# Two-layer transformer stack: table-coded FFN, causal attention and mixture of experts

A Trainium2 kernel in raw Bass, and a series of changes to it. Each change is traced through the code, then its result is given.

The kernel keeps four batches of 512 tokens in `X` in SBUF and runs the six entries of `PHASES` over them, each inside its own block with one program per engine. For each batch the layer norm runs on the vector and Pool engines, the tensor engine transposes `XN` into banks 0 and 1, and the scalar and vector engines split the result into `XH` and `XL` for matmuls in several passes. The FFN and MoE phases pipeline `up`, the nonlinearity, the split into high and low parts and `down` over double-buffered banks and tiles, and an epilogue copies banks 6 and 7 to `YS`, transposes them back and adds them to `X`. The attention phases make the tensor and scalar engines walk one list, `core`, of score, exponential, value and output entries. Inside a block the engines are ordered by hand-counted semaphores, many of which start at `ONE` so that `ring` can express a slot's reuse.

## The inputs

The reference program's inputs, by name, type and shape:

~~~text
L0_attn_x: float32 [4, 512, 256]
L0_attn_Wqkv: float32 [768, 256]
L0_attn_b_qkv: float32 [768]
L0_attn_Wout: float32 [256, 256]
L0_attn_b_out: float32 [256]
L0_ffn_lut: float32 [16]
L0_ffn_gate_idx: int32 [688, 256]
L0_ffn_up_idx: int32 [688, 256]
L0_ffn_down_idx: int32 [256, 688]
L1_attn_Wq: float32 [256, 256]
L1_attn_Wk: float32 [256, 64]
L1_attn_Wv: float32 [256, 64]
L1_attn_Wproj: float32 [256, 256]
L1_ffn_shared_w1: float32 [2, 256, 176]
L1_ffn_shared_b1: float32 [2, 176]
L1_ffn_shared_w2: float32 [2, 176, 256]
L1_ffn_shared_b2: float32 [2, 256]
L1_ffn_routed_w1: float32 [16, 256, 176]
L1_ffn_routed_b1: float32 [16, 176]
L1_ffn_routed_w2: float32 [16, 176, 256]
L1_ffn_routed_b2: float32 [16, 256]
L1_ffn_centroids: float32 [16, 256]
L1_ffn_bias: float32 [16]
~~~

## The kernel

This version passes the check below. Parts that the changes do not touch are left out, as marked.

~~~python
from contextlib import ExitStack
import numpy as np
import concourse.bass as bass
from concourse import mybir
F32 = mybir.dt.float32
F32R = mybir.dt.float32r
BF16 = mybir.dt.bfloat16
I32 = mybir.dt.int32
ACT = mybir.ActivationFunctionType
ALU = mybir.AluOpType
AX = mybir.AxisListType
P = 128
BATCHES = 4
SEQ = 512
D = 256
DH = D // P
TT = SEQ // P
TILES = BATCHES * TT
EPS = 1e-5
HEADS = 16
HD = D // HEADS
KV = 4
FF = 688
FT = -(-FF // P)
FW = [min(P, FF - P * m) for m in range(FT)]
LUT = 16
NS, NR, EF, TOPK = 2, 16, 176, 4
RT = NR * EF // P
ST = -(-NS * EF // P)
MT = RT + ST
MW = [P] * RT + [min(P, NS * EF - P * m) for m in range(ST)]
MORDER = list(range(RT, MT)) + list(range(RT))
PAD = -1.0e30
ONE = 1
PHASES = ["ffn", "attn0", "ffn", "moe", "attn1", "moe"]
ATT_SEMS = ("load", "w_hi", "w_lo", "const", "cast", "zero", "proj", "rope", "sum", "hi", "lo", "v", "v_ready",
            "place_q", "qz", "place_k", "kz", "s", "smax", "mt", "mrow", "row", "st", "exp", "pv", "pv_copied",
            "sums", "recip", "recip_wide", "spread",
            "ctx", "ctx_hi", "ctx_lo", "o", "x", "bias")
def hi_lo(x):
    u = np.asarray(x, np.float32)
    m, e = np.frexp(u.astype(np.float64))
    hi = np.ldexp(np.round(m * 4096) / 4096, e).astype(np.float32)
    return hi, (u - hi).astype(np.float32)
def constants():
    c = {}
    c["c_ident"] = np.eye(P, dtype=np.float32)
    q = np.arange(P)
    c["c_mask"] = np.where(q[None, :] > q[:, None], np.float32(PAD), np.float32(0))
    c["c_maskT"] = c["c_mask"].T.copy()
    unit = np.arange(NR * EF) // EF
    sel = (unit[None, :] == np.arange(NR)[:, None]).astype(np.float32)
    sel = np.concatenate([sel, sel])
    c["c_sel"] = sel
# ... lines 55 to 78 left out
    c["c_cos"] = np.tile(np.cos(ang), (P // HD, 1)).astype(np.float32)
    sign = np.where(np.arange(HD) < HD // 2, np.float32(-1), np.float32(1))[:, None]
    c["c_sin"] = np.tile(sign * np.sin(ang), (P // HD, 1)).astype(np.float32)
    return c
def kernel_program(nc, t, out):
    with ExitStack() as top:
        def sb(ctx, name, shape, dt=F32):
            return ctx.enter_context(nc.sbuf_tensor(name, shape, dt))
        def sem(name):
            return top.enter_context(nc.semaphore(name))
        PS = top.enter_context(nc.psum_tensor("PS", [P, 8, 512], F32))
        X = sb(top, "X", [P, TILES, D])
        XN = sb(top, "XN", [P, 2, TT, D])
        XH = sb(top, "XH", [P, 2, DH, SEQ], F32R)
        XL = sb(top, "XL", [P, 2, DH, SEQ], F32R)
        LST = sb(top, "LST", [P, TT, 6])
        LTMP = sb(top, "LTMP", [P, 5, TT])
        LMEAN = sb(top, "LMEAN", [P, TT])
        LVE = sb(top, "LVE", [P, TT])
        LRS = sb(top, "LRS", [P, TT])
        MHALF = sb(top, "MHALF", [P, TT])
        IDENT = sb(top, "IDENT", [P, P])
        YS = sb(top, "YS", [P, DH, SEQ])
# ... lines 102 to 116 left out
        def ln_stats_dve(dve, b, g):
# ... lines 118 to 125 left out
            dve.tensor_tensor(LTMP[:, 3, :], LTMP[:, 0, :], LTMP[:, 0, :], ALU.mult).then_inc(ln_parts, 1)
            dve.tensor_scalar(LMEAN[:], LTMP[:, 2, :], 0.5, None, ALU.mult).then_inc(ln_parts, 1)
            dve.wait_ge(ln_parts, g * 6 + 5)
            dve.scalar_tensor_tensor(out=LTMP[:, 4, :], in0=LTMP[:, 3, :], scalar=float(D // 4), in1=LTMP[:, 1, :],
# ... lines 130 to 135 left out
        def ln_norm_dve(dve, b, g, par):
            dve.wait_ge(ln_rstd, g + 1)
            for j in range(TT):
                dve.tensor_scalar(XN[:, par, j, :], X[:, bass.ds(b * TT + j, 1), :], LMEAN[:, j:j + 1],
                                  LRS[:, j:j + 1], ALU.subtract, ALU.mult).then_inc(xn_ready, 1)
        def ln_transpose_pe(pe, g, par, banks):
            pe.wait_ge(xn_ready, g * TT + TT)
            for f in range(DH):
                for j in range(TT):
                    mm = pe.transpose(PS[:, banks[f], j * P:(j + 1) * P],
                                      XN[:, par, j, f * P:(f + 1) * P], IDENT[:])
                mm.then_inc(xt_done, 1)
        def ln_hi_act(act, g, par, banks):
            for f in range(DH):
                act.wait_ge(xt_done, g * DH + f + 1)
                act.activation(XH[:, par, f, :], PS[:, banks[f], :], ACT.Copy).then_inc(xh_ready, 1)
        def ln_lo_dve(dve, g, par, banks):
            for f in range(DH):
                dve.wait_ge(xh_ready, g * DH + f + 1)
                dve.tensor_tensor(XL[:, par, f, :], PS[:, banks[f], :], XH[:, par, f, :].bitcast(F32),
                                  ALU.subtract).then_inc(xl_ready, 1)
# ... lines 157 to 169 left out
        with nc.Block() as block:
            @block.sync
            def _(sp):
                for q in (a0["row"], a1["row"]):
                    sp.sem_inc(q, ONE)
                sp.dma_start(IDENT[:], t["c_ident"]).then_inc(ins, 16)
                for b in range(BATCHES):
                    sp.dma_start(X[:, b * TT:(b + 1) * TT, :],
                                 t["L0_attn_x"][b].rearrange("(j p) d -> p j d", p=P)).then_inc(ins, 16)
            @block.gpsimd
            def _(pool):
                for q in (fs["hl"], ms["hl"], a0["ctx_lo"], a1["ctx_lo"]):
                    pool.sem_inc(q, ONE)
                pool.memset(MHALF[:], -0.5).then_inc(ready, 1)
                pool.wait_ge(ready, 1)
                ln_rstd_pool(pool, 0)
            @block.vector
            def _(dve):
                for q in (x_updated, fs["h"], ms["h"], a0["smax"], a0["x"], a1["smax"], a1["x"]):
                    dve.sem_inc(q, ONE)
                dve.wait_ge(ins, 16 * (1 + BATCHES))
                ln_stats_dve(dve, 0, 0)
                ln_norm_dve(dve, 0, 0, 0)
                ln_lo_dve(dve, 0, 0, (0, 1))
            @block.tensor
            def _(pe):
                for q in (y_done, fs["h_used"], ms["h_used"], a0["pv"], a1["pv"]):
                    pe.sem_inc(q, ONE)
                pe.wait_ge(ins, 16 * (1 + BATCHES))
                ln_transpose_pe(pe, 0, 0, (0, 1))
            @block.scalar
            def _(act):
                for q in (y_copied, fs["silu"], ms["relu"], a0["exp"], a1["exp"], a0["pv_copied"], a1["pv_copied"]):
                    act.sem_inc(q, ONE)
                ln_hi_act(act, 0, 0, (0, 1))
        def ring(s, n, k, depth):
            return ONE + s * n + max(k - depth + 1, 0)
        def next_batch(i, u):
            return 2 * i + 1 if u == 0 else 2 - 2 * i
        def epilogue_copy_act(act, e, bias):
            act.wait_ge(y_done, ONE + e * DH + 1)
            if bias is None:
                act.activation(YS[:, 0, :], PS[:, 6, :], ACT.Copy).then_inc(y_copied, 1)
            else:
                act.activation(YS[:, 0, :], PS[:, 6, :], ACT.Identity, bias=bias[:, 0:1]).then_inc(y_copied, 1)
        def epilogue_copy_dve(dve, e, bias):
            dve.wait_ge(y_done, ONE + e * DH + 2)
            if bias is None:
                dve.tensor_copy(YS[:, 1, :], PS[:, 7, :]).then_inc(y_copied, 1)
            else:
                dve.tensor_scalar(YS[:, 1, :], PS[:, 7, :], bias[:, 1:2], None, ALU.add).then_inc(y_copied, 1)
        def epilogue_transpose_pe(pe, e, g, follows=True):
            pe.wait_ge(y_copied, ONE + e * DH + DH)
# ... lines 223 to 230 left out
        def epilogue_add_dve(dve, e, b):
            for jj in range(2):
                dve.wait_ge(yt_done, e * 2 + jj + 1)
                xs = X[:, bass.ds(b * TT + 2 * jj, 2), :]
                dve.scalar_tensor_tensor(out=xs, in0=PS[:, jj, :].rearrange("p (j d) -> p j d", j=2), scalar=0.5,
                                         in1=xs, op0=ALU.mult, op1=ALU.add).then_inc(x_updated, 1)
        def ffn_weights(keep):
            WG = sb(keep, "WGU", [P, 2, 2, DH, FF], F32R)
            WD = sb(keep, "WD", [P, 2, FT, D], F32R)
            with ExitStack() as ctx:
                LB = sb(ctx, "LUTB", [P, LUT])
                DG = sb(ctx, "DIAG", [P, LUT, P])
                DHL = sb(ctx, "DIAGHL", [P, LUT, 2, P], F32R)
                IX = sb(ctx, "IDX", [P, 2, FT, D], I32)
                IXD = sb(ctx, "IDXD", [P, DH, FF], I32)
                MK = sb(ctx, "MASKS", [P, 2, LUT, D], F32R)
# ... lines 247 to 257 left out
                    def _(sp):
                        sp.dma_start(LB[:], t["L0_ffn_lut"].partition_broadcast(P)).then_inc(fs["idx"], 16)
                        full = (FT - 1) * P
                        for gu, name in enumerate(("L0_ffn_gate_idx", "L0_ffn_up_idx")):
                            sp.dma_start(IX[:, gu, 0:FT - 1, :],
                                         t[name][0:full, :].rearrange("(o p) d -> p o d", p=P)).then_inc(fs["idx"], 16)
                            sp.dma_start(IX[0:FF - full, gu, FT - 1, :], t[name][full:FF, :]).then_inc(fs["idx"], 16)
                        sp.dma_start(IXD[:], t["L0_ffn_down_idx"].rearrange("(h p) f -> p h f", p=P)).then_inc(fs["idx"], 16)
                    @block.vector
                    def _(dve):
                        dve.wait_ge(fs["idx"], 96)
                        for k in range(LUT):
                            dve.tensor_scalar(DG[:, k, :], IDENT[:], LB[:, k:k + 1], None,
                                              ALU.mult).then_inc(fs["diag"], 1)
                        dve.wait_ge(fs["diag"], LUT)
                        dve.tensor_copy(DHL[:, :, 0, :], DG[:]).then_inc(fs["diag_hi"], 1)
                        dve.wait_ge(fs["diag_hi"], 1)
                        dve.tensor_tensor(DHL[:, :, 1, :], DG[:], DHL[:, :, 0, :].bitcast(F32),
                                          ALU.subtract).then_inc(fs["diag_lo"], 1)
                        for n, (kind, a, c) in enumerate(units):
                            if n >= 2:
                                dve.wait_ge(fs["sums"], 2 * (n - 1))
                            if kind == "gu":
                                rows, w = FW[c], D
                                src = IX[0:rows, a, c, :]
                            else:
                                rows, w = P, min(2 * P, FF - c * P)
                                src = IXD[:, a, c * P:c * P + w]
                            for k in range(LUT):
                                last = dve.tensor_scalar(MK[0:rows, n % 2, k, 0:w], src, float(k), None, ALU.is_equal)
                            last.then_inc(fs["masks"], 1)
                    @block.tensor
                    def _(pe):
                        pe.wait_ge(fs["diag_lo"], 1)
                        for n, (kind, a, c) in enumerate(units):
                            rows = FW[c] if kind == "gu" else P
                            pe.wait_ge(fs["masks"], n + 1)
                            for i, (cols, w, orows, _) in enumerate(sums(n)):
                                q = 2 * n + i
                                if q >= 4:
                                    pe.wait_ge(fs["sums_used"], q - 3)
                                dst = PS[0:orows, 2 + q % 4, 0:2 * w].rearrange("p (a n) -> p a n", a=2)
                                for k in range(LUT):
                                    mm = pe.matmul(dst, MK[0:rows, n % 2, k, cols], DHL[0:rows, k, :, 0:w],
                                                   start=k == 0, stop=k == LUT - 1)
                                mm.then_inc(fs["sums"], 1)
                    @block.scalar
                    def _(act):
                        for n in range(len(units)):
                            for i, (cols, w, orows, dst) in enumerate(sums(n)):
                                q = 2 * n + i
                                act.wait_ge(fs["sums"], q + 1)
                                act.activation(dst, PS[0:orows, 2 + q % 4, 0:2 * w].rearrange("p (a n) -> p a n", a=2),
                                               ACT.Copy).then_inc(fs["sums_used"], 1)
            return WG, WD
        def ffn_phase(phase, occ, WG, WD, e0):
            with ExitStack() as ctx:
                SG = sb(ctx, f"SG{phase}", [P, 2, SEQ])
                HF = sb(ctx, f"HF{phase}", [P, 2, SEQ])
                HH = sb(ctx, f"HH{phase}", [P, 2, SEQ], F32R)
                HL = sb(ctx, f"HL{phase}", [P, 2, SEQ], F32R)
                block = ctx.enter_context(nc.Block())
                def steps(eng):
                    with eng.Fori(0, BATCHES // 2) as i:
# ... lines 322 to 325 left out
                def _(pe):
                    for i, u, b, s, e, g in steps(pe):
                        def up(m):
                            w = FW[m]
                            for gu, (done, freed) in enumerate((("gate", "silu"), ("up", "h"))):
                                pe.wait_ge(fs[freed], ring(s, FT, m, 2))
                                dst = PS[0:w, 2 + 2 * gu + m % 2, :]
                                cols = slice(m * P, m * P + w)
                                for f in range(DH):
                                    mm = three_passes(pe, dst, WG[:, gu, 0, f, cols], WG[:, gu, 1, f, cols],
                                                      XH[:, u, f, :], XL[:, u, f, :], f == 0, f == DH - 1)
                                mm.then_inc(fs[done], 1)
                        def down(m):
                            w = FW[m]
                            pe.wait_ge(fs["hl"], ONE + s * FT + m + 1)
                            for f in range(DH):
                                cols = slice(f * P, (f + 1) * P)
                                mm = three_passes(pe, PS[:, 6 + f, :], WD[0:w, 0, m, cols], WD[0:w, 1, m, cols],
                                                  HH[0:w, m % 2, :], HL[0:w, m % 2, :], m == 0, m == FT - 1)
                                if m == FT - 1:
                                    mm.then_inc(y_done, 1)
                            mm.then_inc(fs["h_used"], 1) if m < FT - 1 else None
                        pe.wait_ge(xl_ready, g * DH + DH)
                        pe.wait_ge(y_copied, ONE + e * DH)
                        for m in range(FT):
                            up(m)
                            if m >= 1:
                                down(m - 1)
                        pe.wait_ge(x_updated, ONE + e * 2)
                        ln_transpose_pe(pe, g + 1, 1 - u, (0, 1))
                        down(FT - 1)
                        epilogue_transpose_pe(pe, e, g)
                @block.scalar
                def _(act):
                    for i, u, b, s, e, g in steps(act):
                        def silu(m):
                            act.wait_ge(fs["gate"], s * FT + m + 1)
                            act.wait_ge(fs["h"], ring(s, FT, m, 2))
                            act.activation(SG[0:FW[m], m % 2, :], PS[0:FW[m], 2 + m % 2, :],
                                           ACT.Silu).then_inc(fs["silu"], 1)
                        def hi(m):
                            act.wait_ge(fs["h"], ONE + s * FT + m + 1)
                            if m >= 2:
                                act.wait_ge(fs["h_used"], ONE + s * (FT - 1) + m - 1)
                            else:
                                act.wait_ge(y_done, ONE + e * DH)
                            act.activation(HH[0:FW[m], m % 2, :], HF[0:FW[m], m % 2, :], ACT.Copy).then_inc(fs["hh"], 1)
                        for m in range(FT):
                            silu(m)
                            if m >= 1:
                                hi(m - 1)
                        hi(FT - 1)
                        ln_hi_act(act, g + 1, 1 - u, (0, 1))
                        epilogue_copy_act(act, e, None)
                @block.vector
                def _(dve):
                    for i, u, b, s, e, g in steps(dve):
                        nb = next_batch(i, u)
                        for m in range(FT):
                            w = FW[m]
                            dve.wait_ge(fs["silu"], ONE + s * FT + m + 1)
                            dve.wait_ge(fs["up"], s * FT + m + 1)
                            dve.wait_ge(fs["hl"], ring(s, FT, m, 2))
                            dve.tensor_tensor(HF[0:w, m % 2, :], SG[0:w, m % 2, :], PS[0:w, 4 + m % 2, :],
                                              ALU.mult).then_inc(fs["h"], 1)
                            if m == 0:
                                ln_stats_dve(dve, nb, g + 1)
                            if m == 1:
                                ln_norm_dve(dve, nb, g + 1, 1 - u)
                        ln_lo_dve(dve, g + 1, 1 - u, (0, 1))
                        epilogue_copy_dve(dve, e, None)
                        epilogue_add_dve(dve, e, b)
                @block.gpsimd
                def _(pool):
                    for i, u, b, s, e, g in steps(pool):
                        for m in range(FT):
                            w = FW[m]
                            pool.wait_ge(fs["hh"], s * FT + m + 1)
                            pool.tensor_tensor(HL[0:w, m % 2, :], HF[0:w, m % 2, :], HH[0:w, m % 2, :].bitcast(F32),
                                               ALU.subtract).then_inc(fs["hl"], 1)
                            if m == 0:
                                ln_rstd_pool(pool, g + 1)
        def moe_phase(phase, occ, e0):
            with ExitStack() as ctx:
                def mb(name, shape, dt=F32):
                    return sb(ctx, f"{name}_{phase}", shape, dt)
                RING = 4
                WRAW = mb("WRAW", [P, RING, DH * P + D])
                W = mb("W", [P, MT, 2, DH * P + D], F32R)
                B1 = mb("B1", [P, MT])
                SEL = mb("SEL", [P, RT, P], F32R)
# ... lines 417 to 419 left out
                BS = mb("BS", [P, DH])
                CR = mb("CR", [P, DH, NR])
                CT = mb("CT", [P, 2, DH, NR], F32R)
                RB = mb("RB", [P, NR])
                SC = mb("SC", [P, TT, NR + 8])
                V8 = mb("V8", [P, TT, 8])
                MR = mb("MR", [P, TT, NR + 8])
                GK = mb("GK", [P, TT, NR])
                GS = mb("GS", [P, 3, TT])
                G2 = mb("G2", [P, TT, P], F32R)
                GT = mb("GT", [P, 2, SEQ], F32R)
                HR = mb("HR", [P, 2, SEQ])
                HF = mb("HFM", [P, 2, SEQ])
                HH = mb("HHM", [P, 2, SEQ], F32R)
                HL = mb("HLM", [P, 2, SEQ], F32R)
                block = ctx.enter_context(nc.Block())
                LAG = 2
                STEPS = [(b, b % 2, 4 * occ + b, e0 + b, 4 * phase + b) for b in range(BATCHES)]
                LAST = 4 * len(PHASES) - 1
                CONST = 5 * 16
                @block.sync
                def _(sp):
                    for k in range(MT):
                        if k >= RING:
                            sp.wait_ge(ms["w_lo"], occ * MT + k - RING + 1)
                        sp.dma_start(WRAW[:, k % RING, :], t["m_w"][k]).then_inc(ms[f"raw{k % RING}"], 16)
# ... lines 446 to 449 left out
                def _(act):
# ... lines 451 to 460 left out
                    def split_hi(k):
                        m = MORDER[k]
                        act.wait_ge(ms[f"raw{k % RING}"], raw_loads(k))
                        act.activation(W[:, m, 0, :], WRAW[:, k % RING, :], ACT.Copy).then_inc(ms["w_hi"], 1)
                    for b, par, s, e, g in STEPS:
                        def relu(k):
                            m, w = MORDER[k], MW[MORDER[k]]
                            act.wait_ge(ms["hid"], s * MT + k + 1)
                            if m >= RT:
                                act.wait_ge(ms["hl"], ring(s, MT, k, 2))
                                dst = HF
                            else:
                                act.wait_ge(ms["h"], ring(s, RT, k - ST, 2))
                                dst = HR
                            act.activation(dst[0:w, k % 2, :], PS[0:w, 2 + k % 2, :], ACT.Relu,
                                           bias=B1[0:w, m:m + 1]).then_inc(ms["relu"], 1)
                        def hi(k):
                            m, w = MORDER[k], MW[MORDER[k]]
                            if m >= RT:
                                act.wait_ge(ms["relu"], ONE + s * MT + k + 1)
                            else:
                                act.wait_ge(ms["h"], ONE + s * RT + k - ST + 1)
                            if k >= 2:
                                act.wait_ge(ms["h_used"], ring(s, MT - 1, k, 2))
                            else:
                                act.wait_ge(y_done, ONE + e * DH)
                            act.activation(HH[0:w, k % 2, :], HF[0:w, k % 2, :], ACT.Copy).then_inc(ms["hh"], 1)
                        if b == 0:
                            split_hi(0)
                            act.wait_ge(ms["const"], occ * CONST + CONST)
                            act.activation(CT[:, 0, :, :], CR[:], ACT.Copy).then_inc(ms["ct_hi"], 1)
                            split_hi(1)
                            act.activation(B2[:, 0, :], B2R[:], ACT.Copy).then_inc(ms["b2_hi"], 1)
                        for k in range(MT):
                            if b == 0 and k + 2 < MT:
                                split_hi(k + 2)
                            if k == 1 and b == 0:
                                router(s)
                            relu(k)
                            if k >= 1:
                                hi(k - 1)
                            if k == ST and b == 0:
                                gates_in(s)
                            if k == 13 and g < LAST:
# ... lines 505 to 512 left out
                def _(pool):
                    pool.wait_ge(ms["zero"], 3 * occ + 3)
                    pool.dma_start(SEL[0:2 * NR, :, :].rearrange("p m c -> p (m c)"), t["c_sel"]).then_inc(ms["sel"], 16)
                    for b, par, s, e, g in STEPS:
                        def split_lo(k):
                            m = MORDER[k]
                            pool.wait_ge(ms["w_hi"], occ * MT + k + 1)
                            pool.tensor_tensor(W[:, m, 1, :], WRAW[:, k % RING, :], W[:, m, 0, :].bitcast(F32),
                                               ALU.subtract).then_inc(ms["w_lo"], 1)
                        if b == 0:
                            split_lo(0)
                            split_lo(1)
                        for k in range(MT):
                            w = MW[MORDER[k]]
                            if b == 0 and k + 2 < MT:
                                split_lo(k + 2)
                            pool.wait_ge(ms["hh"], s * MT + k + 1)
                            pool.tensor_tensor(HL[0:w, k % 2, :], HF[0:w, k % 2, :], HH[0:w, k % 2, :].bitcast(F32),
                                               ALU.subtract).then_inc(ms["hl"], 1)
                            if k == 5 and g < LAST:
                                ln_rstd_pool(pool, g + 1)
                @block.vector
                def _(dve):
# ... lines 536 to 539 left out
                    dve.wait_ge(ms["const"], CONST * (occ + 1))
                    dve.tensor_tensor(BS[:], BS2[:, 0, :], BS2[:, 1, :], ALU.add).then_inc(ms["bs_sum"], 1)
                    dve.wait_ge(ms["b2_hi"], occ + 1)
                    dve.tensor_tensor(B2[:, 1, :], B2R[:], B2[:, 0, :].bitcast(F32), ALU.subtract).then_inc(ms["b2_lo"], 1)
# ... lines 544 to 560 left out
                    def gate_values(r):
# ... lines 562 to 569 left out
                        link(dve.tensor_reduce(GS[:, 0, :], GK[:], AX.X, ALU.add))
                        link(dve.tensor_scalar(GS[:, 1, :], GS[:, 0, :], 1e-8, None, ALU.max))
                        link(dve.reciprocal(GS[:, 2, :], GS[:, 1, :]))
                        link(dve.tensor_tensor(GK[:], GK[:], GS[:, 2, :].unsqueeze(2).broadcast_to([P, TT, NR]), ALU.mult))
                        if r > 0:
                            dve.wait_ge(ms["gt"], r)
                        link(dve.tensor_copy(G2[:, :, 0:NR], GK[:]))
                        dve.tensor_tensor(G2[:, :, NR:2 * NR], GK[:], G2[:, :, 0:NR].bitcast(F32),
                                          ALU.subtract).then_inc(ms["g2"], 1)
                    for b, par, s, e, g in STEPS:
                        if b == 0:
                            best_scores(s)
                            gate_values(s)
                        else:
                            epilogue_copy_dve(dve, e - 1, BS)
                            epilogue_add_dve(dve, e - 1, b - 1)
                        for r in range(RT):
                            k = ST + r
                            dve.wait_ge(ms["relu"], ONE + s * MT + k + 1)
                            dve.wait_ge(ms["gbc"], s * RT + r + 1)
                            dve.wait_ge(ms["hl"], ring(s, MT, k, 2))
                            dve.tensor_tensor(HF[:, k % 2, :], HR[:, k % 2, :], PS[:, 4 + r % 2, :],
                                              ALU.mult).then_inc(ms["h"], 1)
                            if g < LAST:
# ... lines 594 to 597 left out
                                if r == 11:
                                    ln_lo_dve(dve, g + 1, 1 - par, (0, 1))
                            if r == 7:
                                xs = X[:, b * TT:(b + 1) * TT, :]
                                dve.scalar_tensor_tensor(out=xs, in0=XN[:, par, :, :], scalar=0.5, in1=xs,
                                                         op0=ALU.mult, op1=ALU.add).then_inc(ms["xn_added"], 1)
                            if b < BATCHES - 1:
                                if r == 14:
                                    best_scores(s + 1)
                                if r == 15:
                                    gate_values(s + 1)
                        dve.wait_ge(ms["xn_added"], s + 1)
                    epilogue_copy_dve(dve, e, BS)
                    epilogue_add_dve(dve, e, b)
                @block.tensor
                def _(pe):
                    for b, par, s, e, g in STEPS:
                        def gates(k):
                            r = k - ST
                            pe.wait_ge(ms["h"], ring(s, RT, r, 2))
                            pe.matmul(PS[:, 4 + r % 2, :], SEL[:, r, :], GT[:, s % 2, :], start=True,
                                      stop=True).then_inc(ms["gbc"], 1)
# ... lines 620 to 633 left out
                        def up(k):
                            m, w = MORDER[k], MW[MORDER[k]]
                            if b == 0:
                                pe.wait_ge(ms["w_lo"], occ * MT + k + 1)
                            pe.wait_ge(ms["relu"], ring(s, MT, k, 2))
                            for f in range(DH):
                                cols = slice(f * P, f * P + w)
# ... lines 641 to 643 left out
                        def down(k):
                            m, w = MORDER[k], MW[MORDER[k]]
                            pe.wait_ge(ms["hl"], ONE + s * MT + k + 1)
                            for f in range(DH):
# ... lines 648 to 650 left out
                                if k == MT - 1:
                                    mm.then_inc(y_done, 1)
                            if k < MT - 1:
                                mm.then_inc(ms["h_used"], 1)
                        pe.wait_ge(xl_ready, g * DH + DH)
                        for k in range(MT):
                            up(k)
                            if k == 0 and b == 0:
                                pe.wait_ge(ms["ct_lo"], occ + 1)
                                pe.wait_ge(x_updated, ONE + e * 2)
                                router(s, par)
                            if k == 1 and b > 0:
# ... lines 663 to 672 left out
                            if k == 12 and g < LAST:
                                pe.wait_ge(x_updated, ONE + e * 2)
                                ln_transpose_pe(pe, g + 1, 1 - par, (0, 1))
                            if k == 15 and b < BATCHES - 1:
# ... lines 677 to 692 left out
        def attn_phase(phase, first_layer):
            A = a0 if first_layer else a1
            TILE_ORDER = (0, 2, 1, 3) if first_layer else (0, 2, 1)
            NI = len(TILE_ORDER)
            NK = 8 if first_layer else 2
            NV = 2 if first_layer else 1
            VH = HEADS if first_layer else KV
            COLS = 3 * D if first_layer else 2 * D + 3 * KV * HD
            QUADS = HEADS // 4
# ... lines 702 to 704 left out
            with ExitStack() as ctx:
                def ab(name, shape, dt=F32):
                    return sb(ctx, f"{name}_{phase}", shape, dt)
                W = ab("W", [P, 2, O0 + QUADS * D], F32R)
                PLACE = ab("PLACE", [P, 4, 4, P], F32R)
                PICK = ab("PICK", [P, 4])
                KX = ab("KX", [P, SEQ])
                IDB = ab("IDB", [P, P], BF16)
                MKB = ab("MKB", [P, P], BF16)
                MTB = ab("MTB", [P, P], BF16)
                QZ = ab("QZ", [P, HEADS, SEQ], F32R)
                KS = ab("KS", [P, NK, SEQ], F32R)
                QKH = ab("QKH", [P, QUADS, SEQ], F32R)
                QKL = ab("QKL", [P, QUADS, SEQ], F32R)
                V = ab("V", [P, TT, VH, 2 * HD])
                NM = ab("NM", [P, TT, HEADS])
                MROW = ab("MROW", [4, 2, SEQ], F32R)
                TRI = [sum(SEQ - P * x for x in range(kt)) for kt in range(TT + 1)]
                PT = ab("PT", [P, 2, 2, TRI[TT]])
                WR = PT[:].rearrange("p a b n -> p (a b n)")[:, 0:O0 + QUADS * D]
                RECIP = ab("RECIP", [P, TT * 4])
                def r_wide(u):
                    return XN[:, u, 0:2, :].rearrange("p j (z r) -> p (j z) r", r=2 * HD)
                if first_layer:
                    QX = ab("QX", [P, HEADS])
                    BQK = ab("BQK", [P, 4])
                    BVB = ab("BVB", [P, D])
                    BOB = ab("BOB", [P, D])
                else:
                    COS = ab("COS", [P, SEQ])
                    SIN = ab("SIN", [P, SEQ])
                    RA = ab("RA", [P, 2, SEQ])
                    RB_ = ab("RB", [P, 2, SEQ])
                    RC = ab("RC", [P, 3, SEQ])
# ... lines 739 to 742 left out
                            b = 2 * i + u
                            yield i, u, b, b, 4 * phase + b
                LEAD = 24
                core = [("PLACE", 0)]
                for k in range(0, 2 * (4 * QUADS * 2 + 8) + LEAD, 2):
                    x = (k - LEAD) // 2
                    if k // 2 + 1 < HEADS // 2:
                        core.append(("PLACE", k // 2 + 1))
                    for kk in (k, k + 1):
                        if kk == k + 1 and 0 <= x < 2 * HEADS:
                            core.append(("ST", x))
                        if kk < 4 * HEADS:
                            core.append(("S", kk))
                        if kk >= 17 and (kk - 17) % 16 == 0 and (kk - 17) // 16 < QUADS:
                            core.append(("NMT", (kk - 17) // 16))
                    if k in (30, 36, 70):
                        core.append(({30: "LN_STATS", 36: "LN_NORM", 70: "LN_T"}[k], 0))
                    if 0 <= x - 2 < 2 * HEADS:
                        core.append(("PV", x - 2))
                    for name, at in (("COPY", 9), ("SUMS", 10), ("SPREAD", 11), ("HI", 12)):
                        if x >= at and (x - at) % 8 == 0 and (x - at) // 8 < QUADS:
                            core.append((name, (x - at) // 8))
                    core += [("OUT", q) for q, at in enumerate((34, 36, 37, 38)) if x == at]
                for name, n in (("PLACE", 8), ("S", 64), ("NMT", 4), ("ST", 32), ("PV", 32), ("COPY", 4),
                                ("SUMS", 4), ("SPREAD", 4), ("HI", 4), ("OUT", 4), ("LN_T", 1)):
                    assert [x for x in core if x[0] == name] == [(name, y) for y in range(n)], name
                def bank7_read(a, event):
                    done = [x for x in core[:core.index(event)] if x[0] in ("NMT", "SUMS", "SPREAD")]
                    if not done:
                        return A["qz"], 16 * a + 16
# ... lines 773 to 777 left out
                def _(sp):
                    sp.dma_start(WR, t["a0_w" if first_layer else "a1_w"]).then_inc(A["load"], 16)
                    consts = [(PICK[:], t["c_pick"]), (KX[:], t["c_kx"])]
                    if first_layer:
                        consts += [(BQK[:], t["a0_bqk"]), (BVB[:], t["a0_bv"].partition_broadcast(P)),
                                   (BOB[:], t["a0_bo"].partition_broadcast(P)), (QX[:], t["c_qx"])]
                    else:
                        consts += [(COS[:], t["c_cos"]), (SIN[:], t["c_sin"])]
                    for dst, src in consts:
                        sp.dma_start(dst, src).then_inc(A["const"], 16)
                    for i, u, b, a, g in steps(sp):
                        for y in range(QUADS):
                            sp.wait_ge(A["mrow"], 4 * a + y + 1)
                            for zi in range(4):
                                z = 4 * y + zi
                                row = 64 * (z % 2) + 50
                                sp.dma_start(QZ[row:row + 1, z, :].bitcast(F32),
                                             MROW[zi:zi + 1, y % 2, :].bitcast(F32)).then_inc(A["row"], 16)
                N_CONST = 16 * (6 if first_layer else 4)
# ... lines 797 to 827 left out
                def _(act):
# ... lines 829 to 831 left out
                    for i, u, b, a, g in steps(act):
# ... lines 833 to 841 left out
                        for kind, k in core:
# ... lines 843 to 857 left out
                            if kind == "ST":
                                p, kt = divmod(k, TT)
                                n = SEQ - P * kt
                                if kt == 0:
                                    act.wait_ge(A["pv"], ring(a, 8, p, 2))
                                for zi in range(2):
                                    v = 2 * k + zi
                                    act.wait_ge(A["st"], 64 * a + v + 1)
                                    act.activation(PT[:, p % 2, zi, TRI[kt]:TRI[kt] + n], PS[:, 3 + v % 3, 0:n],
                                                   ACT.Exp, scale=0.25).then_inc(A["exp"], 1)
                            if kind == "COPY":
                                act.wait_ge(A["pv"], ONE + 8 * a + 2 * k + 2)
                                act.wait_ge(A["ctx_lo"], ring(a, 4, k, 2))
                                act.activation(YS[:, k % 2, :], PS[:, 6, :], ACT.Copy).then_inc(A["pv_copied"], 1)
                            if kind == "HI":
# ... lines 873 to 944 left out
                def _(pe):
# ... lines 946 to 949 left out
                    for i, u, b, a, g in steps(pe):
# ... lines 951 to 978 left out
                        for kind, k in core:
# ... lines 980 to 997 left out
                            if kind == "S":
# ... lines 999 to 1005 left out
                                if k >= 3:
                                    pe.wait_ge(A["smax"], ring(a, 64, k, 3))
                                pe.matmul(PS[:, k % 3, 0:P * (qt + 1)], QZ[:, z, tok],
                                          KS[:, kidx(z), 0:P * (qt + 1)], start=True, stop=False)
# ... lines 1010 to 1016 left out
                            if kind == "ST":
# ... lines 1018 to 1022 left out
                                for zi in range(2):
                                    z, v = 2 * n + zi, 2 * k + zi
                                    if v >= 3:
                                        pe.wait_ge(A["exp"], ring(a, 64, v, 3))
                                    pe.matmul(PS[:, 3 + v % 3, 0:SEQ - P * kt], KS[:, kidx(z), kt * P:(kt + 1) * P],
                                              QZ[:, z, kt * P:SEQ], start=True, stop=False)
# ... lines 1029 to 1031 left out
                            if kind == "PV":
                                n, kt = divmod(k, TT)
                                pe.wait_ge(A["exp"], ONE + 64 * a + 2 * k + 2)
                                if k % 8 == 0:
                                    pe.wait_ge(A["pv_copied"], ONE + 4 * a + k // 8)
# ... lines 1037 to 1056 left out
                                    mm = pe.matmul(PS[:, 7, j * P:(j + 1) * P],
                                                   r_wide(u)[:, 4 * j:4 * j + 4, :].rearrange("p z r -> p (z r)"), IDENT[:],
                                                   start=True, stop=True)
                                mm.then_inc(A["spread"], 1)
                            if kind == "LN_T":
                                pe.wait_ge(A["smax"], ONE + 64 * a + 64)
                                ln_transpose_pe(pe, g + 1, 1 - u, (0, 1))
                            if kind == "OUT":
                                if k == 0:
                                    pe.wait_ge(A["exp"], ONE + 64 * a + 64)
                                pe.wait_ge(A["ctx_lo"], ONE + 4 * a + k + 1)
                                cols = slice(O0 + k * D, O0 + (k + 1) * D)
                                for j in range(TT):
                                    tok = slice(j * P, (j + 1) * P)
                                    mm = three_passes(pe, PS[:, 2 + j, 0:D], QKH[:, k, tok], QKL[:, k, tok],
                                                      W[:, 0, cols], W[:, 1, cols], k == 0, k == QUADS - 1)
                                    if k == QUADS - 1 and j % 2:
                                        mm.then_inc(A["o"], 1)
        def run(kinds, first_phase, WG=None, WD=None):
            for phase, kind in enumerate(kinds, first_phase):
                seen = PHASES[:phase].count(kind)
                e0 = BATCHES * sum(x in ("ffn", "moe") for x in PHASES[:phase])
                if kind == "ffn":
                    ffn_phase(phase, seen, WG, WD, e0)
                elif kind == "moe":
                    moe_phase(phase, seen, e0)
                else:
                    attn_phase(phase, kind == "attn0")
        lut_phases = max([n + 1 for n, x in enumerate(PHASES) if x == "ffn"], default=0)
        with ExitStack() as keep:
            if lut_phases:
                WG, WD = ffn_weights(keep)
# ... lines 1089 to 1092 left out
            def _(sp):
                for b in range(BATCHES):
                    sp.dma_start(out[b].rearrange("(j p) d -> p j d", p=P),
                                 X[:, b * TT:(b + 1) * TT, :]).then_inc(stored, 16)
                sp.wait_ge(stored, 16 * BATCHES)
_INS = ["L0_attn_x", "L0_attn_Wqkv", "L0_attn_b_qkv", "L0_attn_Wout", "L0_attn_b_out", "L0_ffn_lut",
# ... lines 1099 to 1129 left out
    def qkv_columns(w):
        return w.reshape(DH, P, -1).transpose(1, 0, 2).reshape(P, -1)
# ... lines 1132 to 1143 left out
def kernel(**inputs):
# ... lines 1145 to 1149 left out
    t = {n: nc.dram_tensor("in_" + n, a.shape, mybir.dt.from_np(a.dtype), kind="ExternalInput").ap()
         for n, a in arrays.items()}
    shape = (BATCHES, SEQ, D)
    out = nc.dram_tensor("out_x", shape, F32, kind="ExternalOutput").ap()
# ... lines 1154 to 1157 left out
~~~

## The check

Each version is built for the chip and then run in the instruction-level simulator with its race detector on. The run must end, and the outputs must be finite and agree with the reference within bounds. A version can fail by a data race (a PSUM bank conflict among them), a semaphore race, a deadlock, NaN or inf, wrong values, a read of memory that it has not written, or a refusal by the build. The simulator fills memory that was never written with NaN and refuses most reads of bytes that still belong to an earlier tile.

## Change 1, to the kernel above

~~~diff
--- before.py
+++ after.py
@@ -349,10 +349,11 @@
                         pe.wait_ge(y_copied, ONE + e * DH)
                         for m in range(FT):
                             up(m)
+                            if m == 3:
+                                pe.wait_ge(x_updated, ONE + e * 2)
+                                ln_transpose_pe(pe, g + 1, 1 - u, (0, 1))
                             if m >= 1:
                                 down(m - 1)
-                        pe.wait_ge(x_updated, ONE + e * 2)
-                        ln_transpose_pe(pe, g + 1, 1 - u, (0, 1))
                         down(FT - 1)
                         epilogue_transpose_pe(pe, e, g)
                 @block.scalar
@@ -374,8 +375,9 @@
                             silu(m)
                             if m >= 1:
                                 hi(m - 1)
+                            if m == 4:
+                                ln_hi_act(act, g + 1, 1 - u, (0, 1))
                         hi(FT - 1)
-                        ln_hi_act(act, g + 1, 1 - u, (0, 1))
                         epilogue_copy_act(act, e, None)
                 @block.vector
                 def _(dve):
~~~

In `ffn_phase`, the tensor engine's `ln_transpose_pe` for the next batch moves to between `up(3)` and `down(2)`, and the scalar engine's `ln_hi_act` moves to after `hi(3)`. Two things are to be checked: whether banks 0 and 1 and `XH[:, 1 - u]` are free when they are rewritten, and whether the waits on `xn_ready`, `x_updated` and `xt_done` form no cycle in the new order.

`epilogue_add_dve` reads banks 0 and 1 and adds 2 to `x_updated` per epilogue. The moved lines keep `pe.wait_ge(x_updated, ONE + e * 2)` ahead of the transposes, so epilogue `e - 1` has left both banks, and `pe.wait_ge(xl_ready, g * DH + DH)` at the top of the step covers the copies for `g`. `up` writes banks 2 to 5 and `down` banks 6 and 7. The previous step's matmuls read `XH[:, 1 - u]`; matmuls complete in program order (the Trainium skill, "TensorE: Matmul & The Clock Gate"), so `xt_done` implies that they are over.

`FT` is 6. `up(3)` waits for `fs["h"]` at `ONE + 6s + 2`, so the product of `m` = 1 exists and `ln_norm_dve` follows it. That needs `ln_rstd`, which Pool computes after `HL` of `m` = 0, fed by `hi(0)`. None of these needs a matmul behind `up(3)`.

On the scalar engine, `silu(4)` awaits `up(4)`, which is issued behind the transposes, so `xt_done` has its count when `ln_hi_act` is reached. `hi(3)` needs only `down(1)` and the product of `up(3)`. Every wait points backward.

Verdict: it passes the check.

Result: the version passed the check.

## Change 2, on top of change 1

~~~diff
--- before.py
+++ after.py
@@ -394,8 +394,8 @@
                                 ln_stats_dve(dve, nb, g + 1)
                             if m == 1:
                                 ln_norm_dve(dve, nb, g + 1, 1 - u)
-                        ln_lo_dve(dve, g + 1, 1 - u, (0, 1))
-                        epilogue_copy_dve(dve, e, None)
+                            if m == 4:
+                                ln_lo_dve(dve, g + 1, 1 - u, (0, 1))
                         epilogue_add_dve(dve, e, b)
                 @block.gpsimd
                 def _(pool):
~~~

In the vector program of `ffn_phase`, `ln_lo_dve` moves into the loop at `m == 4`, and the call to `epilogue_copy_dve` is removed. Two things are to be checked: whether `xh_ready` can reach its count while the vector engine waits at `m == 4`, and whether `y_copied` reaches the count in `epilogue_transpose_pe` with bank 7 copied into `YS[:, 1, :]`.

On the scalar engine `ln_hi_act` follows `silu(4)` and `hi(3)`. `hi(3)` awaits `fs["h"]` at `ONE + s * FT + 4`, given by the vector product of `m` = 3, and `silu(4)` awaits one less. Both products precede `ln_lo_dve` in the vector program, and the transposes stand right behind `up(3)`. So `xh_ready` reaches its count while the vector engine waits, and this place holds.

`epilogue_transpose_pe` awaits `y_copied` at `ONE + e * DH + DH`, which is 3 for `e` = 0. The semaphore starts at `ONE`, and `epilogue_copy_act` adds 1 for `YS[:, 0, :]`. The other addition belonged to `epilogue_copy_dve`, which also copied bank 7 into `YS[:, 1, :]`. The count stays at 2, and the tensor engine stops.

The vector engine then waits in `epilogue_add_dve` for `yt_done` at 1, which those transposes supply. The scalar engine enters the next step, where `silu(0)` awaits `fs["gate"]` at 7 with 6 given. The seventh comes from an `up(0)` behind the stopped wait, and the scalar engine's next addition to `y_copied` lies behind that `silu(0)`. The circle is closed.

Verdict: it deadlocks.

Result: the version deadlocked.

~~~text
DeadlockException: Deadlock detected!
simulate(): machine quiescent with 6 timeline(s) still parked — deadlock:
  Core 0: PE waits for ACT, ACT waits for PE.
  The program has branches, so an instruction said to be still to come may never run.
  Core 0: PE is stuck at I-17545 (FusedRegOps, just before kernel.py:228): y_copied (Sem112) is 2 and must be >= 3. ACT I-1665 (Activation, kernel.py:212) adds 1 on each pass of its loop, and ACT is stuck in that loop at I-1671; 19 more instructions would add to it.
  Core 0: ACT is stuck at I-1671 (EventSemaphore, just before kernel.py:365): f_gate (Sem122) is 6 and must be >= 7. PE I-1231 (Matmult, kernel.py:160) adds 1 on each pass of its loop, and PE is stuck in that loop at I-17545; 23 more instructions would add to it.
[cut]
~~~

## Change 3, to the kernel above

~~~diff
--- before.py
+++ after.py
@@ -1063,7 +1063,7 @@
                                 ln_transpose_pe(pe, g + 1, 1 - u, (0, 1))
                             if kind == "OUT":
                                 if k == 0:
-                                    pe.wait_ge(A["exp"], ONE + 64 * a + 64)
+                                    pe.wait_ge(A["exp"], ONE + 32 * a + 32)
                                 pe.wait_ge(A["ctx_lo"], ONE + 4 * a + k + 1)
                                 cols = slice(O0 + k * D, O0 + (k + 1) * D)
                                 for j in range(TT):
~~~

In `attn_phase`, the tensor engine's wait on `A["exp"]` before the first `OUT` changes from `ONE + 64 * a + 64` to `ONE + 32 * a + 32`. Two things are to be checked: whether every `Exp` read of banks 3 to 5 is finished when `OUT` writes `PS[:, 2 + j, 0:D]`, and whether the `PV` waits ahead of `OUT` in `core` reach the step's full `A["exp"]` count.

The exponentials number 64 per step: 32 `ST` entries, each with two of index `v = 2 * k + zi`, read from bank `3 + v % 3`. Each adds 1 to `A["exp"]`, so `ONE + 64 * a + 64` means that the step's last reads of banks 3 to 5 are finished. `OUT` writes `PS[:, 2 + j, 0:D]`, which is banks 2 to 5. The new count, `ONE + 32 * a + 32`, is 33 for `a` = 0, where the full count is 65, so by itself it covers half of the reads.

The `PV` branch waits on the same semaphore with `pe.wait_ge(A["exp"], ONE + 64 * a + 2 * k + 2)`. For `k` = 31 that is `ONE + 64 * a + 64`. In `core`, `PV` `x - 2` is appended in round `x`, so `PV` 31 stands in round 33. `OUT` 0 is appended at `x == 34`.

The tensor engine walks `core` in order and starts its matmuls in program order (the Trainium skill, "TensorE: Matmul & The Clock Gate"). The wait of `PV` 31 has therefore passed before any `OUT` matmul, and the changed wait is already satisfied whenever it is reached.

Verdict: it passes the check.

Result: the version passed the check.

## Change 4, to the kernel above

~~~diff
--- before.py
+++ after.py
@@ -607,7 +607,6 @@
                                 if r == 15:
                                     gate_values(s + 1)
                         dve.wait_ge(ms["xn_added"], s + 1)
-                    epilogue_copy_dve(dve, e, BS)
                     epilogue_add_dve(dve, e, b)
                 @block.tensor
                 def _(pe):
@@ -749,14 +748,14 @@
                     if k // 2 + 1 < HEADS // 2:
                         core.append(("PLACE", k // 2 + 1))
                     for kk in (k, k + 1):
-                        if kk == k + 1 and 0 <= x < 2 * HEADS:
-                            core.append(("ST", x))
                         if kk < 4 * HEADS:
                             core.append(("S", kk))
                         if kk >= 17 and (kk - 17) % 16 == 0 and (kk - 17) // 16 < QUADS:
                             core.append(("NMT", (kk - 17) // 16))
                     if k in (30, 36, 70):
                         core.append(({30: "LN_STATS", 36: "LN_NORM", 70: "LN_T"}[k], 0))
+                    if 0 <= x < 2 * HEADS:
+                        core.append(("ST", x))
                     if 0 <= x - 2 < 2 * HEADS:
                         core.append(("PV", x - 2))
                     for name, at in (("COPY", 9), ("SUMS", 10), ("SPREAD", 11), ("HI", 12)):
~~~

The change removes the `epilogue_copy_dve` call that follows the batch loop in `moe_phase`, and places each `ST` entry of `core` after the `S`, `NMT` and LN entries of its round. Two things are to be checked: whether the new `core` order leaves the `A["exp"]` and `A["smax"]` waits free of a cycle, and whether `y_copied` reaches its awaited count for the last batch.

In the new order a round holds `S` `k`, `S` `k + 1`, then `ST` `x`, then `PV` `x - 2`. `S` `k` awaits `A["smax"]` at `ring(a, 64, k, 3)`, the maximum of `S` `k - 3`. `ST` awaits `A["exp"]` at `ring(a, 64, v, 3)`, which belongs to an earlier `ST`. `PV` `k` awaits the exponentials of `ST` `k`, two rounds back. Each of these waits names an earlier entry, and in the printed waits `S` and `ST` do not name each other, so this place holds.

The first MoE phase is phase 3, with `e0` = 8 and last epilogue `e` = 11. `epilogue_transpose_pe` awaits `y_copied` at `ONE + 11 * 2 + 2`, or 25. The eleven earlier epilogues bring the count from 1 to 23, since the in-loop call with `e - 1` stays for 8, 9 and 10. `epilogue_copy_act` makes it 24, and the removed call was the other addition.

The tensor engine stops at 24. The vector engine goes straight to `epilogue_add_dve` and awaits `yt_done` at 23, which the blocked transposes supply. Its next addition to `y_copied` lies in phase 5, behind that wait. Each engine waits for the other.

Verdict: it deadlocks.

Result: the version deadlocked.

~~~text
DeadlockException: Deadlock detected!
simulate(): machine quiescent with 7 timeline(s) still parked — deadlock:
  Core 0: ACT waits for PL, PL waits for ACT.
  The program has branches, so an instruction said to be still to come may never run.
  Core 0: ACT is stuck at I-10328 (EventSemaphore, just before kernel.py:829): barrier_Pool_Activation_PE_DVE_SP_release (Sem97) is 0 and must be >= 1. PL I-10337 (EventSemaphore, just before kernel.py:798) would add 4, but comes 1 instruction after I-10336, where PL is stuck; 3 more instructions would add to it.
[cut]
~~~

## Change 5, to the kernel above

~~~diff
--- before.py
+++ after.py
@@ -309,6 +309,8 @@
                                 act.wait_ge(fs["sums"], q + 1)
                                 act.activation(dst, PS[0:orows, 2 + q % 4, 0:2 * w].rearrange("p (a n) -> p a n", a=2),
                                                ACT.Copy).then_inc(fs["sums_used"], 1)
+                            if n == 9:
+                                ln_hi_act(act, 0, 0, (0, 1))
             return WG, WD
         def ffn_phase(phase, occ, WG, WD, e0):
             with ExitStack() as ctx:
~~~

In the scalar program of `ffn_weights`, a call `ln_hi_act(act, 0, 0, (0, 1))` is added after unit 9, repeating the call of the opening block. Two things are to be checked: whether banks 0 and 1 still hold the first batch's transposes at that point, and whether every later wait on `xh_ready` in `ln_lo_dve` still implies that its own `XH` half is written.

The matmuls of `ffn_weights` write bank `2 + q % 4`, so banks 0 and 1 keep the transposes of the opening block. `xt_done` already stands at 2, and the added call awaits 1 and 2. It writes the same values into `XH[:, 0]` again, so the data at this place are unharmed.

Each call of `ln_hi_act` also adds `DH` = 2 to `xh_ready`. The opening block brings it to 2 and the added call to 4, all before the first `silu` in the scalar program. In the first FFN step `g` is 0, and `ln_lo_dve(dve, g + 1, 1 - u, (0, 1))` awaits 3 and 4. Both waits pass at once.

Scalar and vector queues are strict FIFO (the Trainium skill, "TensorE: Matmul & The Clock Gate"). The vector subtraction stands directly behind the product of `m` = 5. The scalar engine must first see that product in `hi(5)`, copy `HH`, and only then write `XH[:, 1]` for the first time. The subtraction therefore reads `XH[:, 1, 0, :]` unwritten. Its PSUM operand loses its order against the new transposes too, but banks 0 and 1 hold written data, so `XH` is what stops it.

Verdict: it reads memory that it has not written, or goes out of bounds.

Result: the version read memory that it had not written, or went out of bounds.

~~~text
RuntimeError: Attempt to read data for sbuf tensor XH (id: 8) accessed memory that's uninitialized
~~~
